# A change to a kernel

A Trainium2 kernel in raw Bass. Each change is traced through the code before it is run; then its result is given, and at the end why.

## The inputs

From the reference program:

~~~python
kernel_name = 'mk_gnn_ffn_d2_gnn_r16_5592f5'
~~~

The reference program's inputs, by name, type and shape:

~~~text
x: float32 [3125, 256]
src: int32 [103125]
dst: int32 [103125]
L0_gnn_W: float32 [4, 64, 256]
L0_gnn_att: float32 [4, 128]
L0_ffn_sW1: float32 [256, 256]
L0_ffn_sb1: float32 [256]
L0_ffn_sW2: float32 [256, 128]
L0_ffn_sb2: float32 [128]
L0_ffn_sW3: float32 [128, 256]
L0_ffn_sb3: float32 [256]
L0_ffn_eW1: float32 [4, 256, 128]
L0_ffn_eb1: float32 [4, 128]
L0_ffn_eW2: float32 [4, 128, 64]
L0_ffn_eb2: float32 [4, 64]
L0_ffn_eW3: float32 [4, 64, 256]
L0_ffn_eb3: float32 [4, 256]
L0_ffn_gW: float32 [256, 4]
L0_ffn_gb: float32 [4]
L1_gnn_W1: float32 [256, 256]
L1_gnn_b1: float32 [256]
L1_gnn_W2: float32 [256, 256]
L1_gnn_b2: float32 [256]
L1_gnn_a: float32 [1]
L1_ffn_attention_mask: float32 [8, 1, 1, 256]
L1_ffn_wr: float32 [256, 1]
L1_ffn_br: float32 [1]
L1_ffn_w1: float32 [256, 1024]
L1_ffn_b1: float32 [1024]
L1_ffn_w2: float32 [1024, 256]
L1_ffn_b2: float32 [256]
~~~

## The kernel

This version passes the check below. Parts that the changes do not touch are left out, as marked.

~~~python
import concourse.bass as bass
from concourse import mybir
from contextlib import ExitStack, contextmanager
FP32 = mybir.dt.float32
BF16 = mybir.dt.bfloat16
I32 = mybir.dt.int32
ALU = mybir.AluOpType
ACT = mybir.ActivationFunctionType
AXX = mybir.AxisListType.X
N = 3125
P = 125
T = N // P
U = 5
F = 256
KF = F // 128
HEADS = 4
DH = F // HEADS
E = 103125
ROW = E // P
# ... lines 20 to 27 left out
BIG = 1e30
BANKS = [(0, 1), (2, 3), (4,)]
# ... lines 30 to 35 stand in the diff
def scope(nc):
    with ExitStack() as ctx:
        sems = []
        def sb(name, shape, dt):
            return ctx.enter_context(nc.sbuf_tensor(name, shape, dt))
        def pb(name, shape, dt):
            return ctx.enter_context(nc.psum_tensor(name, shape, dt))
        def sem(name):
            sems.append(ctx.enter_context(nc.semaphore(name)))
            return sems[-1]
# ... lines 46 to 49 left out
                def _(sp):
                    for s in sems:
                        sp.sem_clear(s)
# ... lines 53 to 111 left out
def gat_project_phase(k):
    nc = k.nc
    v, a, t_ = nc.vector, nc.scalar, nc.tensor
    with scope(nc) as (sb, pb, sem):
        X = sb("x_in", [P, T, F], FP32)
        H = sb("h_batch", [P, U, F], FP32)
        HT = sb("hT_batch", [128, KF, QB], FP32)
# ... lines 119 to 126 left out
        eps = sb("eps", [P, 1], FP32)
# ... lines 128 to 134 stand in the diff
        x_loaded, w_loaded, att_loaded = sem("x_loaded"), sem("w_loaded"), sem("att_loaded")
        wt_psum, wt_ready = sem("wt_psum"), sem("wt_ready")
        stats_done, std_done = sem("stats_done"), sem("std_done")
# ... lines 138 to 145 stand in the diff
                sp.dma_start(X[:, :, :], k.x.rearrange("(t p) f -> p t f", p=P)).then_inc(x_loaded, 16)
                sp.dma_start(w_rows[:, :, :],
                             k.L0_gnn_W.rearrange("h o i -> (h o) i").rearrange("(q r) i -> r q i", r=128)).then_inc(w_loaded, 16)
                for j in range(2):
                    sp.dma_start(att_b[:, j, :, :],
                                 k.L0_gnn_att[:, j * DH:(j + 1) * DH].unsqueeze(0).to_broadcast([P, HEADS, DH])).then_inc(att_loaded, 16)
                with sp.Fori(0, U) as i:
                    sp.wait_ge(zs_ready, i + 1)
                    for u in range(U):
                        sp.dma_start(k.z_dram[:, bass.ds(i * U + u, 1), :, :].rearrange("h a p c -> p (a h) c"),
# ... lines 156 to 167 stand in the diff
                v.memset(z[:, :, :, :], 1.0)
                dve.sem_inc(z_free, 3)
                dve.wait_ge(x_loaded, 16)
                layernorm_stats(nc, dve, v, X, st, mv, MV)
# ... lines 172 to 196 left out
                normalize_batch(v, X, H, MV, rstd, 0, h_ready, t_ready, dve, True)
                with dve.Fori(1, U) as i:
                    normalize_batch(v, X, H, MV, rstd, i, h_ready, t_ready, dve, False)
# ... lines 200 to 205 stand in the diff
                act.wait_ge(wt_psum, 1)
                a.activation(wT[:, :, :], ps_w[:, :, :], ACT.Copy)
                a.drain().then_inc(wt_ready, 1)
                act.wait_ge(stats_done, 1)
                a.activation(std[:, :], MV[:, :, 1], ACT.Sqrt, bias=eps[:, 0:1])
# ... lines 211 to 217 stand in the diff
                pe.wait_ge(w_loaded, 16)
# ... lines 219 to 223 left out
                def products(i):
                    for b, tiles in enumerate(BANKS):
                        pe.wait_ge(ht_ready, 3 * i + b + 1)
                        pe.wait_ge(z_free, 3 * i + b + 1)
                        for s, u in enumerate(tiles):
                            for q in range(KF):
                                last = t_.matmul(ps_z[0:P, b, s * F:(s + 1) * F], HT[:, q, u * P:(u + 1) * P], wT[:, q, :],
                                                 start=(q == 0), stop=(q == KF - 1))
                        last.then_inc(z_ready, 1)
                transpose_batch(pe, t_, k, H, ps_t, h_ready, ht_ready, t_ready, 0, True)
                with pe.Fori(1, U) as i:
                    transpose_batch(pe, t_, k, H, ps_t, h_ready, ht_ready, t_ready, i, False)
# ... lines 236 to 242 stand in the diff
    NB = 2 * U
    with scope(nc) as (sb, pb, sem):
# ... lines 245 to 260 left out
        junk = sb("junk", [P, ROW], FP32)
# ... lines 262 to 264 left out
        rows = sb("rows", [P, NB, ROW], I32)
# ... lines 266 to 383 left out
            def _(pe):
                pe.wait_ge(heads_in, 1)
                t_.matmul(ps_h[0:P, 0:P], k.ones[0:P, 0:P], diag[:, :], start=True, stop=True)
                t_.matmul(ps_h[0:P, P:P + 1], k.ones[0:P, 0:P], nd[:, :], start=True, stop=True)
                t_.drain().then_inc(heads_psum, 1)
                pe.wait_ge(seg_ready, 1)
                t_.transpose(ps_h[0:1, 0:P], span1[:, :], k.ident[0:P, 0:P])
                t_.drain().then_inc(span_psum, 1)
                pe.wait_ge(cut_ready, 1)
                transpose_cuts(t_, k, rq, lo, ps_q, ps_l)
                t_.drain().then_inc(cut_psum, 1)
# ... lines 395 to 414 left out
    for cut, ps in ((k.rowG, ps_q), (k.colG, ps_l)):
# ... lines 416 to 422 left out
PAIR = [0, 1, 2, 0, 1]
# ... lines 424 to 429 stand in the diff
    with scope(nc) as (sb, pb, sem):
        M = 2 * U
        iota_rep = sb("iota_rep", [128, P, M], BF16)
        row_hot = sb("row_hot", [128, U, P, M], BF16)
# ... lines 434 to 452 stand in the diff
                            dve.wait_ge(hist_done, U * (i - 1) + u + 1)
                        for cut, hot in ((k.rowG, row_hot), (k.colG, col_hot)):
# ... lines 455 to 480 stand in the diff
                        act.wait_ge(blk_stored, 16 * (j + 1))
                        for u in range(U):
                            act.wait_ge(hist_done, U * i + u + 1)
                            for b, groups in enumerate(HB):
                                n = len(groups) * G
                                a.activation(
                                    blk[:, bass.ds(j % 2, 1), :, bass.ds(w * P + u * G * U + groups[0] * G, n)].rearrange("p a t d -> p (a t) d"),
# ... lines 488 to 494 stand in the diff
                            a.activation(tr[:, bass.ds(i % 2, 1), r * TQ * P:(r * TQ + n) * P].rearrange("p a c -> p (a c)"),
                                         ps_tr[0:P, r % 2, 0:n * P], ACT.Copy).then_inc(tr_done, 1)
            @block.tensor
            def _(pe):
                with pe.Fori(0, U) as j:
                    with pe.Fori(0, U) as w:
# ... lines 501 to 512 left out
                        for r in range(NTB):
                            pe.wait_ge(tr_done, NTB * i + r + 1 + (1 if r == 0 else 0))
                            for s in range(min(TQ, T - r * TQ)):
                                last = t_.matmul(ps_tr[0:P, r % 2, s * P:(s + 1) * P],
                                                 blk[:, bass.ds(j % 2, 1), r * TQ + s, bass.ds(w * P, P)].rearrange("p a d -> p (a d)"),
                                                 k.ident_bf[0:P, 0:P], start=True, stop=True)
                            last.then_inc(tr_psum, 1)
            @block.sync
# ... lines 521 to 530 stand in the diff
                                     tr[:, bass.ds(i % 2, 1), :].rearrange("p a s -> p (a s)")).then_inc(tr_stored, 16)
                    sp.wait_ge(blk_stored, 16 * j + 32)
                    sp.dma_start(k.counts[:, bass.ds(j * QB, QB)].rearrange("(t p) d -> p t d", p=P),
                                 blk[:, bass.ds(j % 2, 1), :, :].rearrange("p a t d -> p (a t) d")).then_inc(blk_stored, 16)
                sp.wait_ge(blk_stored, 16 * U + 32)
                sp.wait_ge(tr_stored, 16 * T + 32)
def more_windows_phase(k, r):
    nc = k.nc
    v, t_, g = nc.vector, nc.tensor, nc.gpsimd
# ... lines 540 to 583 left out
            def _(pe):
                pe.wait_ge(cut_ready, 1)
                transpose_cuts(t_, k, rq, lo, ps_q, ps_l)
                t_.drain().then_inc(cut_psum, 1)
# ... lines 588 to 594 left out
            def _(dve):
                nc.vector.memset(zero[:, :], 0.0)
                nc.vector.drain().then_inc(zero_set, 1)
            @block.sync
            def _(sp):
                sp.wait_ge(zero_set, 1)
                with sp.Fori(0, T) as t:
                    sp.dma_start(k.counts_low[bass.ds(t * P, P), :], zero[:, :]).then_inc(cleared, 16)
                sp.wait_ge(cleared, 16 * T)
def more_counts_phase(k):
    nc = k.nc
    v, t_ = nc.vector, nc.tensor
# ... lines 607 to 613 left out
        acc = sb("m_acc", [P, T, P], FP32)
        ps = pb("m_ps", [128, 2, 512], FP32)
# ... lines 616 to 620 left out
            def _(sp):
                sp.sem_inc(stored, 32)
                with sp.Fori(0, T) as i:
                    sp.wait_ge(stored, 32 * (i + 1))
                    sp.dma_start(high[:, :, :], tile(k.counts, i)).then_inc(in_done, 16)
                    sp.dma_start(low[:, :, :], tile(k.counts_low, i)).then_inc(in_done, 16)
                    sp.wait_ge(sum_done, i + 1)
                    sp.dma_start(tile(k.counts, i), high[:, :, :]).then_inc(stored, 16)
                    sp.dma_start(tile(k.counts_low, i), low[:, :, :]).then_inc(stored, 16)
                sp.wait_ge(stored, 32 * (T + 1))
# ... lines 631 to 655 left out
            def _(pe):
                with pe.Fori(0, T) as i:
                    for u in range(U):
                        pe.wait_ge(hot_done, U * i + u + 1)
                        for b, groups in enumerate(HB):
                            for s, gg in enumerate(groups):
                                for c in range(2):
                                    last = t_.matmul(ps[0:P, b, s * P:(s + 1) * P], col_hot[:, :, c * U + gg], row_hot[:, :, c * U + gg],
                                                     start=(c == 0), stop=(c == 1))
                        last.then_inc(hist_done, 1)
def transpose_counts_phase(k, name, counts, countsT, with_max):
    nc = k.nc
    v, t_ = nc.vector, nc.tensor
    with scope(nc) as (sb, pb, sem):
        tile = sb(name + "tile", [P, T, P], BF16)
        tr = sb(name + "tr", [P, N], BF16)
        absent = sb(name + "absent", [P, N], BF16)
# ... lines 673 to 683 stand in the diff
                    sp.wait_ge(tr_done, i + 1)
                    sp.dma_start(countsT[bass.ds(i * P, P), :], tr[:, :]).then_inc(stored, 16)
                sp.wait_ge(stored, 16 * (T + 1))
            @block.tensor
            def _(pe):
                with pe.Fori(0, T) as i:
                    pe.wait_ge(tile_in, 16 * (i + 1))
                    for t in range(T):
                        last = t_.matmul(ps[0:P, t // TQ, (t % TQ) * P:(t % TQ + 1) * P], tile[:, t, :], k.ident_bf[0:P, 0:P],
                                         start=True, stop=True)
# ... lines 694 to 699 stand in the diff
                        n = min(TQ, T - b * TQ)
                        v.tensor_copy(tr[:, b * TQ * P:(b * TQ + n) * P], ps[0:P, b, 0:n * P])
                    v.drain()
                    if with_max:
# ... lines 704 to 710 stand in the diff
                        v.drain()
                    v.nop().then_inc(tr_done, 1)
# ... lines 713 to 716 left out
def gat_attend_phase(k, name, planes):
# ... lines 718 to 739 stand in the diff
        row_in = sem(name + "row_in")
        cz_in = [sem(name + f"cz_in{s}") for s in range(RC)]
        exp_done, e2_free, w_done, pv_done = sem(name + "exp_done"), sem(name + "e2_free"), sem(name + "w_done"), sem(name + "pv_done")
        head_out, back_psum, back_out = sem(name + "head_out"), sem(name + "back_psum"), sem(name + "back_out")
        act_passed = sem(name + "act_passed")
# ... lines 745 to 870 left out
def gat_finish_phase(k):
    nc = k.nc
    v = nc.vector
    with scope(nc) as (sb, pb, sem):
        den = sb("den", [P, HEADS, T], FP32)
        x_in = sem("x_in_again")
        with nc.Block() as block:
            @block.sync
            def _(sp):
                sp.dma_start(k.X[:, :, :], k.x.rearrange("(t p) f -> p t f", p=P)).then_inc(x_in, 16)
            @block.vector
            def _(dve):
# ... lines 883 to 890 left out
                dve.wait_ge(x_in, 16)
                for h in range(HEADS):
# ... lines 893 to 898 stand in the diff
    return ap.rearrange("(p a) -> p a", a=1)
def moe_phase(k):
    nc = k.nc
    v, a, t_ = nc.vector, nc.scalar, nc.tensor
    X = k.X
# ... lines 904 to 907 left out
    with scope(nc) as (sb, pb, sem):
        H = sb("h_moe", [P, U, F], FP32)
        HT = sb("hT_moe", [128, KF, QB], FP32)
# ... lines 911 to 940 left out
        ps_t = pb("ps_tm", [128, 3, 512], FP32)
# ... lines 942 to 1063 left out
                def copies(i):
                    for b, tiles in enumerate(BANKS):
                        act.wait_ge(t_ready, 3 * i + b + 1)
                        n = len(tiles)
                        a.activation(HT[:, :, tiles[0] * P:(tiles[0] + n) * P].rearrange("p q (u c) -> p u q c", c=P),
                                     ps_t[:, b, 0:n * KF * P].rearrange("p (u q c) -> p u q c", u=n, c=P), ACT.Copy).then_inc(ht_ready, 1)
# ... lines 1070 to 1169 left out
    rows = R3[:, bass.ds(i * U, U), :]
# ... lines 1171 to 1182 left out
def conv_input_phase(k, name, weights, source, R3):
    nc = k.nc
    v, a, t_, g = nc.vector, nc.scalar, nc.tensor, nc.gpsimd
    X = k.X
    with scope(nc) as (sb, pb, sem):
        H = sb(name + "h", [P, U, F], FP32)
        HT = sb(name + "hT", [128, KF, QB], FP32)
        W = sb(name + "w", [128, KF, F], FP32)
        full = sb(name + "full", [P, U, F], FP32)
        rest = sb(name + "rest", [P, U, F], FP32)
# ... lines 1193 to 1198 left out
        ps_t = pb(name + "ps_t", [128, 3, 512], FP32)
# ... lines 1200 to 1204 left out
        full_done, hi_done, rest_done, mid_done = sem(name + "full"), sem(name + "hi"), sem(name + "rest_d"), sem(name + "mid")
        with nc.Block() as block:
            @block.sync
            def _(sp):
                sp.dma_start(W[:, :, :], weights.rearrange("(q i) o -> i q o", i=128)).then_inc(w_in, 16)
# ... lines 1210 to 1260 left out
                def copies(i, first):
                    for b, tiles in enumerate(BANKS):
                        act.wait_ge(t_ready, 3 * i + b + 1)
                        if not first:
                            act.wait_ge(z_ready, 3 * (i - 1) + b + 1)
                        n = len(tiles)
                        a.activation(HT[:, :, tiles[0] * P:(tiles[0] + n) * P].rearrange("p q (u c) -> p u q c", c=P),
                                     ps_t[:, b, 0:n * KF * P].rearrange("p (u q c) -> p u q c", u=n, c=P), ACT.Copy).then_inc(ht_ready, 1)
# ... lines 1269 to 1297 left out
    v, a, t_ = nc.vector, nc.scalar, nc.tensor
    X = k.X
# ... lines 1300 to 1302 left out
        full = sb(name + "full", [P, U, F], FP32)
        rest = sb(name + "rest", [P, U, F], FP32)
        num = sb(name + "num", [P, U], FP32)
        one = sb(name + "one", [P, U], FP32)
        inv = sb(name + "inv", [P, U], FP32)
        bias_b = sb(name + "bias", [P, F], FP32)
        slope = sb(name + "slope", [P, 1], FP32)
        ps = pb(name + "ps", [128, U, 512], FP32)
# ... lines 1311 to 1315 left out
            def _(sp):
                if kind != "edges":
                    sp.dma_start(bias_b[:, :], bias.unsqueeze(0).to_broadcast([P, F])).then_inc(b_in, 16)
                    sp.dma_start(slope[:, :], k.args["L1_gnn_a"].unsqueeze(0).to_broadcast([P, 1])).then_inc(b_in, 16)
                with sp.Fori(0, U) as i:
                    for s in range(NS):
                        sp.wait_ge(c_used, NS * i + s + 1)
                        sp.dma_start(ring[:, s % U, :, :],
                                     planes[s // U][(s % U) * QB:(s % U + 1) * QB, bass.ds(i * QB, QB)].rearrange("(t p) d -> p t d", p=P))\
                            .then_inc(c_in[s % U], 16)
# ... lines 1326 to 1383 left out
            def _(act):
                if kind == "edges":
                    split_parts_act(act, a, full, rest, out3, full_done, hi_done, rest_done, mid_done)
def ffn_phase(k):
    nc = k.nc
    v, a, t_ = nc.vector, nc.scalar, nc.tensor
    X, wr = k.X, k.args
# ... lines 1391 to 1393 left out
    with scope(nc) as (sb, pb, sem):
        H = sb("f_h", [P, U, F], FP32)
        HT = sb("f_hT", [128, KF, QB], FP32)
# ... lines 1397 to 1405 left out
        b2 = sb("f_b2", [P, F], FP32)
# ... lines 1407 to 1413 stand in the diff
        w_row = sb("f_w_row", [P, N], FP32)
        junk = sb("f_junk", [P, N], BF16)
        prod = sb("f_prod", [P, U, F], FP32)
        before = sb("f_before", [P, P], FP32)
# ... lines 1418 to 1421 left out
        ps_t = pb("f_ps_t", [128, 3, 512], FP32)
# ... lines 1423 to 1449 left out
            def _(pool):
                nc.gpsimd.affine_select(out=before[:, :], in_=k.ones[0:P, 0:P], compare_op=ALU.is_gt, fill=0.0, base=0,
                                        pattern=[[-1, P]], channel_multiplier=1)
                nc.gpsimd.drain().then_inc(tri_done, 1)
# ... lines 1454 to 1522 left out
                def copies(i):
                    for b, tiles in enumerate(BANKS):
                        act.wait_ge(t_ready, 3 * i + b + 1)
                        n = len(tiles)
                        a.activation(HT[:, :, tiles[0] * P:(tiles[0] + n) * P].rearrange("p q (u c) -> p u q c", c=P),
                                     ps_t[:, b, 0:n * KF * P].rearrange("p (u q c) -> p u q c", u=n, c=P), ACT.Copy).then_inc(ht_ready, 1)
# ... lines 1529 to 1586 left out
def enter_branch(nc):
    for engine in (nc.sync, nc.gpsimd, nc.vector, nc.scalar, nc.tensor):
        engine.nop()
def program(nc, **args):
# ... lines 1591 to 1595 left out
    def dram(name, shape, dt):
# ... lines 1597 to 1602 stand in the diff
    k.counts = dram("counts", [N, N], BF16)
    k.countsT = dram("countsT", [N, N], BF16)
    k.counts_low = dram("counts_low", [N, N], BF16)
    k.countsT_low = dram("countsT_low", [N, N], BF16)
    with scope(nc) as (sb, pb, sem):
        k.rows_in, k.win_in, k.more_in = sem("rows_in"), sem("win_in"), sem("more_in")
        k.ident = sb("ident", [128, 128], FP32)
        k.ident_bf = sb("ident_bf", [128, 128], BF16)
        k.ones = sb("ones", [128, 128], FP32)
        k.iota_row = sb("iota_row", [128, P], BF16)
        k.es = sb("es", [P, T, HEADS], FP32)
        k.ed = sb("ed", [P, T, HEADS], FP32)
        k.mx = sb("mx", [P, T, HEADS], FP32)
        k.base = sb("base_seg", [P, U], FP32)
# ... lines 1617 to 1638 stand in the diff
            conv_step_phase(k, name + "1e_", counts, k.pa, "edges", out3=k.pb)
            conv_step_phase(k, name + "1n_", countsT, k.pb, "hidden", bias=k.args["L1_gnn_b1"], target=hidden)
            conv_input_phase(k, name + "2i_", k.args["L1_gnn_W2"], hidden, k.pb)
# ... lines 1642 to 1660 stand in the diff
            with nc.Else():
                enter_branch(nc)
                convolutions("one", [k.counts], [k.countsT])
# ... lines 1664 to 1669 left out
def kernel(**inputs):
# ... lines 1671 to 1676 left out
    for name in _INS:
        a = _np.ascontiguousarray(inputs[name])
        arrays[f"in_{name}_dram"] = a
        args[name] = nc.dram_tensor(f"in_{name}_dram", a.shape, _mybir.dt.from_np(a.dtype), kind="ExternalInput").ap()
    args["out"] = nc.dram_tensor("out_0_dram", (3125, 256), _mybir.dt.float32, kind="ExternalOutput").ap()
# ... lines 1682 to 1684 left out
~~~

## The check

Each version is built for the chip and then run in the instruction-level simulator with its race detector on. The run must end, and the outputs must be finite and agree with the reference within bounds. A version can fail by a data race, a semaphore race, a deadlock, NaN or inf, wrong values, a read of memory that it has not written, or a refusal by the build. The simulator fills memory that was never written with NaN and refuses most reads of bytes that still belong to an earlier tile.

## Change 1, to the kernel above

~~~diff
--- before.py
+++ after.py
@@ -30,6 +30,11 @@
 QB = U * P
 X3 = 770
 PART = [(0, 257), (258, 256), (514, 256)]
+D1 = DH + 1
+W3 = 3 * D1
+ARENA = T * HEADS * 2 * W3
+WIDE = 30.0
+MASK_SCALE = 2.0 ** 80
 class Env:
     pass
 @contextmanager
@@ -128,7 +133,13 @@
         z = sb("z_batch", [P, U, HEADS, DH + 1], FP32)
         prod = sb("prod", [P, U, 2, HEADS, DH], FP32)
         ered = sb("ered", [P, U, 2, HEADS], FP32)
-        esT = sb("esT", [HEADS * T, P], FP32)
+        esT = sb("esT", [HEADS * T, 2, P], FP32)
+        ends = sb("es_ends", [P, 2, HEADS], FP32)
+        ends8 = sb("es_ends8", [2 * HEADS, 1], FP32)
+        diag8 = sb("es_diag8", [2 * HEADS, 2 * HEADS], FP32)
+        limits = sb("es_limits", [P, 2, HEADS], FP32)
+        wide = sb("es_wide", [P, HEADS], FP32)
+        wide1 = sb("es_wide1", [P, 1], FP32)
         ps_t = pb("ps_t", [128, 3, 512], FP32)
         ps_z = pb("ps_z", [128, 3, 512], FP32)
         ps_w = pb("ps_w", [128, KF, F], FP32)
@@ -138,8 +149,8 @@
         h_ready, t_ready, ht_ready = sem("h_ready"), sem("t_ready"), sem("ht_ready")
         z_ready, z_free = sem("z_ready"), sem("z_free")
         zs_ready, zs_free = sem("zs_ready"), sem("zs_free")
-        es_done, esT_psum, esT_done, es_stored, es_loaded = (sem("es_done"), sem("esT_psum"), sem("esT_done"),
-                                                             sem("es_stored"), sem("es_loaded"))
+        es_done, esT_psum, esT_done, es_stored = sem("es_done"), sem("esT_psum"), sem("esT_done"), sem("es_stored")
+        ends_done, ends_psum, diag_done, limits_psum = sem("ends_done"), sem("ends_psum"), sem("diag_done"), sem("limits_psum")
         with nc.Block() as block:
             @block.sync
             def _(sp):
@@ -156,12 +167,9 @@
                                      z[:, u, :, :]).then_inc(zs_free, 16)
                 sp.wait_ge(zs_free, 16 * (T + U))
                 sp.wait_ge(esT_done, 1)
-                sp.dma_start(k.es_dram[:, :, :].rearrange("t h p -> (t h) p"), esT[:, :]).then_inc(es_stored, 16)
-                sp.wait_ge(es_stored, 16)
-                for h in range(HEADS):
-                    sp.dma_start(k.es_row[:, h, :].rearrange("q (t p) -> q t p", p=P),
-                                 k.es_dram[:, h, :].unsqueeze(0).to_broadcast([P, T, P])).then_inc(es_loaded, 16)
-                sp.wait_ge(es_loaded, 16 * HEADS)
+                for j, rows in enumerate((k.es_dram, k.ed_dram)):
+                    sp.dma_start(rows.rearrange("t h p -> (t h) p"), esT[:, j, :]).then_inc(es_stored, 16)
+                sp.wait_ge(es_stored, 32)
             @block.vector
             def _(dve):
                 v.memset(eps[:, :], EPS)
@@ -200,6 +208,28 @@
                     logits(i - 1)
                 logits(U - 1)
                 v.nop().then_inc(es_done, 1)
+                v.tensor_reduce(out=ends[:, 0, :], in_=k.es[:, :, :].rearrange("p t h -> p h t"), axis=AXX, op=ALU.max)
+                v.tensor_reduce(out=ends[:, 1, :], in_=k.es[:, :, :].rearrange("p t h -> p h t"), axis=AXX, op=ALU.min)
+                v.drain()
+                v.tensor_scalar(ends[:, 1, :], ends[:, 1, :], -1.0, None, ALU.mult)
+                v.drain().then_inc(ends_done, 1)
+                dve.wait_ge(ends_psum, 1)
+                v.tensor_reduce(out=ends8[:, :], in_=ps_w[0:2 * HEADS, 0, 0:P], axis=AXX, op=ALU.max)
+                v.drain()
+                v.tensor_scalar(diag8[:, :], k.ident[0:2 * HEADS, 0:2 * HEADS], ends8[:, 0:1], None, ALU.mult)
+                v.drain().then_inc(diag_done, 1)
+                dve.wait_ge(limits_psum, 1)
+                v.tensor_copy(limits[:, :, :].rearrange("p j h -> p (j h)"), ps_w[0:P, 0, 0:2 * HEADS])
+                v.drain()
+                v.tensor_copy(k.top[:, :], limits[:, 0, :])
+                v.tensor_tensor(out=wide[:, :], in0=limits[:, 0, :], in1=limits[:, 1, :], op=ALU.add)
+                v.drain()
+                v.tensor_reduce(out=wide1[:, :], in_=wide[:, :], axis=AXX, op=ALU.max)
+                v.drain()
+                v.tensor_scalar(wide1[:, :], wide1[:, :], WIDE, 2.0, ALU.is_gt, ALU.mult)
+                v.drain()
+                v.tensor_tensor(out=k.rounds[0:1, :], in0=k.rounds[0:1, :], in1=wide1[0:1, :], op=ALU.max)
+                v.drain()
             @block.scalar
             def _(act):
                 act.sem_inc(zs_free, 16 * U)
@@ -211,7 +241,7 @@
                 a.drain().then_inc(std_done, 1)
                 copy_transposed(act, a, ps_t, HT, t_ready, z_ready, ht_ready)
                 act.wait_ge(esT_psum, 1)
-                a.activation(esT[:, :], ps_t[0:HEADS * T, 0, 0:P], ACT.Copy)
+                a.activation(esT[:, :, :].rearrange("r j p -> r (j p)"), ps_t[0:HEADS * T, 0, 0:2 * P], ACT.Copy)
                 a.drain().then_inc(esT_done, 1)
             @block.tensor
             def _(pe):
@@ -236,7 +266,14 @@
                     products(i - 1)
                 products(U - 1)
                 pe.wait_ge(es_done, 1)
-                t_.transpose(ps_t[0:HEADS * T, 0, 0:P], k.es[:, :, :].rearrange("p t h -> p (t h)"), k.ident[0:P, 0:P]).then_inc(esT_psum, 1)
+                t_.transpose(ps_t[0:HEADS * T, 0, 0:P], k.es[:, :, :].rearrange("p t h -> p (t h)"), k.ident[0:P, 0:P])
+                t_.transpose(ps_t[0:HEADS * T, 0, P:2 * P], k.ed[:, :, :].rearrange("p t h -> p (t h)"), k.ident[0:P, 0:P]).then_inc(esT_psum, 1)
+                pe.wait_ge(ends_done, 1)
+                t_.transpose(ps_w[0:2 * HEADS, 0, 0:P], ends[:, :, :].rearrange("p j h -> p (j h)"), k.ident[0:P, 0:P])
+                t_.drain().then_inc(ends_psum, 1)
+                pe.wait_ge(diag_done, 1)
+                t_.matmul(ps_w[0:P, 0, 0:2 * HEADS], k.ones[0:2 * HEADS, 0:P], diag8[:, :], start=True, stop=True)
+                t_.drain().then_inc(limits_psum, 1)
 def edge_windows_phase(k):
     nc = k.nc
     v, a, t_, g = nc.vector, nc.scalar, nc.tensor, nc.gpsimd
@@ -424,6 +461,8 @@
 BACK = [2, 2, 5, 3, 3]
 TQ = 4
 NTB = (T + TQ - 1) // TQ
+def zparts(k):
+    return k.arena[:, :].rearrange("p (t h e c d) -> p t h e c d", t=T, h=HEADS, e=2, c=3)
 def count_phase(k):
     nc = k.nc
     v, a, t_ = nc.vector, nc.scalar, nc.tensor
@@ -434,19 +473,39 @@
         col_hot = sb("col_hot", [128, U, P, M], BF16)
         blk = sb("blk", [P, 2, T, QB], BF16)
         tr = sb("tr", [P, 2, N], BF16)
-        absent = sb("absent", [P, N], BF16)
-        junk = sb("junk_max", [P, N], BF16)
-        mx1 = sb("mx1", [P, HEADS], FP32)
+        u_dst = sb("u_dst", [P, T, HEADS], FP32)
+        m_dst = sb("m_dst", [P, T, HEADS], FP32)
+        src_exp = sb("src_exp", [P, T, HEADS, 2], FP32)
+        z = sb("z_tile_in", [P, 2, HEADS, D1], FP32)
+        zc = sb("z_tile_now", [P, HEADS, D1], FP32)
+        ex = sb("src_exp_now", [P, HEADS, 2], FP32)
+        part = sb("z_part", [P, 3, HEADS, 2, D1], BF16)
+        full = sb("z_full", [P, HEADS, 2, D1], FP32)
+        rest = sb("z_rest", [P, HEADS, 2, D1], FP32)
         ps = pb("ps_hist", [128, 3, 2, 512], FP32)
         ps_tr = pb("ps_tr", [128, 2, 512], FP32)
         hot_done, hist_done, blk_done = sem("hot_done"), sem("hist_done"), sem("blk_done")
         tr_psum, tr_done = sem("tr_psum"), sem("tr_done")
-        blk_stored, tr_stored, max_done = sem("blk_stored"), sem("tr_stored"), sem("max_done")
+        blk_stored, tr_stored = sem("blk_stored"), sem("tr_stored")
+        terms_done, exps_done, z_in, z_read = sem("terms_done"), sem("exps_done"), sem("z_in"), sem("z_read")
         with nc.Block() as block:
             @block.vector
             def _(dve):
                 v.tensor_copy(iota_rep[:, :, :], k.iota_row[:, :].unsqueeze(2).to_broadcast([128, P, M]))
                 v.drain()
+                top_b = k.top[:, :].unsqueeze(1).to_broadcast([P, T, HEADS])
+                v.tensor_tensor(out=src_exp[:, :, :, 0], in0=k.es[:, :, :], in1=top_b, op=ALU.subtract)
+                v.tensor_tensor(out=u_dst[:, :, :], in0=k.ed[:, :, :], in1=top_b, op=ALU.add)
+                v.tensor_scalar(k.es_mask[:, :, :], k.es[:, :, :], MASK_SCALE, None, ALU.mult)
+                v.drain()
+                v.tensor_scalar(src_exp[:, :, :, 1], src_exp[:, :, :, 0], 0.01, None, ALU.mult)
+                v.tensor_scalar(k.dst_exp[:, :, :, 1], u_dst[:, :, :], 0.01, None, ALU.mult)
+                v.drain()
+                v.tensor_tensor(out=m_dst[:, :, :], in0=u_dst[:, :, :], in1=k.dst_exp[:, :, :, 1], op=ALU.max)
+                v.drain()
+                v.tensor_tensor(out=k.dst_exp[:, :, :, 0], in0=u_dst[:, :, :], in1=m_dst[:, :, :], op=ALU.subtract)
+                v.tensor_tensor(out=k.dst_exp[:, :, :, 1], in0=k.dst_exp[:, :, :, 1], in1=m_dst[:, :, :], op=ALU.subtract)
+                v.drain().then_inc(terms_done, 1)
                 def hots(i, first):
                     for u in range(U):
                         if not first:
@@ -455,26 +514,40 @@
                             v.tensor_tensor(out=hot[:, u, :, :], in0=iota_rep[:, :, :],
                                             in1=cut[:, bass.ds(i * U + u, 1), :].to_broadcast([128, P, M]),
                                             op=ALU.is_equal).then_inc(hot_done, 1)
-                def maxima(t):
-                    dve.wait_ge(tr_done, NTB * (t + 1) + 2)
-                    v.tensor_scalar(absent[:, :], tr[:, bass.ds(t % 2, 1), :].rearrange("p a n -> p (a n)"), 0.0, -BIG,
-                                    ALU.is_equal, ALU.mult)
-                    v.drain()
-                    for h in range(HEADS):
-                        v.tensor_tensor_reduce(out=junk[:, :], in0=k.es_row[:, h, :], in1=absent[:, :], scale=1.0,
-                                               scalar=-3e38, op0=ALU.add, op1=ALU.max, accum_out=mx1[:, h:h + 1])
-                        v.drain()
-                    v.tensor_copy(k.mx[:, bass.ds(t, 1), :].rearrange("p a h -> p (a h)"), mx1[:, :])
-                    v.drain().then_inc(max_done, 1)
                 hots(0, True)
                 with dve.Fori(1, T) as i:
                     hots(i, False)
-                    maxima(i - 1)
-                maxima(T - 1)
+            @block.gpsimd
+            def _(pool):
+                g = nc.gpsimd
+                pool.wait_ge(exps_done, 1)
+                with pool.Fori(0, T) as t:
+                    pool.wait_ge(z_in, 16 * (t + 1))
+                    g.tensor_copy(zc[:, :, :], z[:, bass.ds(t % 2, 1), :, :].rearrange("p a h c -> p (a h) c"))
+                    g.tensor_copy(ex[:, :, :], src_exp[:, bass.ds(t, 1), :, :].rearrange("p a h e -> p (a h) e"))
+                    g.drain().then_inc(z_read, 1)
+                    for e in range(2):
+                        g.tensor_tensor(out=full[:, :, e, :], in0=zc[:, :, :], in1=ex[:, :, e:e + 1].to_broadcast([P, HEADS, D1]), op=ALU.mult)
+                    g.drain()
+                    g.tensor_copy(part[:, 0], full[:, :, :, :])
+                    g.drain()
+                    g.tensor_tensor(out=rest[:, :, :, :], in0=full[:, :, :, :], in1=part[:, 0], op=ALU.subtract)
+                    g.drain()
+                    g.tensor_copy(part[:, 1], rest[:, :, :, :])
+                    g.drain()
+                    g.tensor_tensor(out=part[:, 2], in0=rest[:, :, :, :], in1=part[:, 1], op=ALU.subtract)
+                    g.drain()
+                    for c in range(3):
+                        g.tensor_copy(zparts(k)[:, bass.ds(t, 1), :, :, c, :].rearrange("p a h e c -> p (a h) e c"), part[:, c])
+                    g.drain()
             @block.scalar
             def _(act):
                 act.sem_inc(tr_done, 2)
                 act.sem_inc(blk_done, U)
+                act.wait_ge(terms_done, 1)
+                a.activation(src_exp[:, :, :, :], src_exp[:, :, :, :], ACT.Exp)
+                a.activation(k.dst_exp[:, :, :, :], k.dst_exp[:, :, :, :], ACT.Exp)
+                a.drain().then_inc(exps_done, 1)
                 with act.Fori(0, U) as j:
                     with act.Fori(0, U) as w:
                         i = j * U + w
@@ -488,7 +561,6 @@
                                     ps[0:P, PAIR[u], b, 0:n * T].rearrange("p (d t) -> p t d", t=T), ACT.Copy)
                             a.drain().then_inc(blk_done, 1)
                         act.wait_ge(tr_stored, 16 * (i + 1))
-                        act.wait_ge(max_done, i + 1)
                         for r in range(NTB):
                             n = min(TQ, T - r * TQ)
                             act.wait_ge(tr_psum, NTB * i + r + 1)
@@ -521,10 +593,13 @@
             def _(sp):
                 sp.sem_inc(blk_stored, 32)
                 sp.sem_inc(tr_stored, 32)
-                sp.sem_inc(max_done, 2)
+                sp.sem_inc(z_read, 2)
                 with sp.Fori(0, U) as j:
                     with sp.Fori(0, U) as w:
                         i = j * U + w
+                        sp.wait_ge(z_read, i + 1)
+                        sp.dma_start(z[:, bass.ds(i % 2, 1), :, :].rearrange("p a h c -> p (a h) c"),
+                                     k.z_dram[:, bass.ds(i, 1), :, :].rearrange("h a p c -> p (a h) c")).then_inc(z_in, 16)
                         sp.wait_ge(tr_done, NTB * (i + 1) + 2)
                         sp.wait_ge(tr_stored, 16 * i + 32)
                         sp.dma_start(k.countsT.rearrange("(t p) s -> t p s", p=P)[bass.ds(i, 1), :, :].rearrange("a p s -> (a p) s"),
@@ -673,11 +748,17 @@
         junk = sb(name + "junk", [P, N], BF16)
         mx1 = sb(name + "mx1", [P, HEADS], FP32)
         ps = pb(name + "ps", [128, NTB, 512], FP32)
+        es_row = k.arena[0:P, 0:2 * HEADS * N].bitcast(FP32).rearrange("p (h n) -> p h n", h=HEADS)
         tile_in, tr_psum, tr_done, stored = sem(name + "tile_in"), sem(name + "psum"), sem(name + "done"), sem(name + "stored")
+        es_loaded = sem(name + "es_loaded")
         with nc.Block() as block:
             @block.sync
             def _(sp):
                 sp.sem_inc(stored, 16)
+                if with_max:
+                    for h in range(HEADS):
+                        sp.dma_start(es_row[:, h, :].rearrange("q (t p) -> q t p", p=P),
+                                     k.es_dram[:, h, :].unsqueeze(0).to_broadcast([P, T, P])).then_inc(es_loaded, 16)
                 with sp.Fori(0, T) as i:
                     sp.wait_ge(stored, 16 * (i + 1))
                     sp.dma_start(tile[:, :, :], counts.rearrange("(t p) d -> p t d", p=P)[:, :, bass.ds(i * P, P)]).then_inc(tile_in, 16)
@@ -694,6 +775,8 @@
                     last.then_inc(tr_psum, 1)
             @block.vector
             def _(dve):
+                if with_max:
+                    dve.wait_ge(es_loaded, 16 * HEADS)
                 with dve.Fori(0, T) as i:
                     dve.wait_ge(tr_psum, i + 1)
                     for b in range(NTB):
@@ -704,7 +787,7 @@
                         v.tensor_scalar(absent[:, :], tr[:, :], 0.0, -BIG, ALU.is_equal, ALU.mult)
                         v.drain()
                         for h in range(HEADS):
-                            v.tensor_tensor_reduce(out=junk[:, :], in0=k.es_row[:, h, :], in1=absent[:, :], scale=1.0,
+                            v.tensor_tensor_reduce(out=junk[:, :], in0=es_row[:, h, :], in1=absent[:, :], scale=1.0,
                                                    scalar=-3e38, op0=ALU.add, op1=ALU.max, accum_out=mx1[:, h:h + 1])
                             v.drain()
                         v.tensor_copy(k.mx[:, bass.ds(i, 1), :].rearrange("p a h -> p (a h)"), mx1[:, :])
@@ -718,22 +801,21 @@
     nc = k.nc
     v, a, t_ = nc.vector, nc.scalar, nc.tensor
     TT = T * len(planes)
-    RC, R1, R2 = 3, 3, 2
+    RC, R1, R2 = 2, 3, 2
     NC = (N + 511) // 512
     NR = (T + 6) // 7
-    D1 = DH + 1
     with scope(nc) as (sb, pb, sem):
         ec = sb(name + "edge_max", [P, T, HEADS], FP32)
         has = sb(name + "has_edge", [P, T, HEADS], FP32)
         rows = sb(name + "row_terms", [P, 2, HEADS, T], FP32)
         rowsT = sb(name + "row_termsT", [HEADS * T, 2, P], FP32)
         es_now = sb(name + "es_now", [P, 2, T], FP32)
-        row_b = sb(name + "row_b", [P, 2, 2, N], FP32)
-        cnt = sb(name + "cnt", [P, RC, N], BF16)
+        row_b = k.arena[0:P, 0:8 * N].bitcast(FP32).rearrange("p (r j n) -> p r j n", r=2, j=2)
+        cnt = k.arena[0:P, 10 * N:(10 + RC) * N].rearrange("p (r n) -> p r n", r=RC)
         zt = sb(name + "z_tile", [P, RC, D1], FP32)
         e1 = sb(name + "exp_full", [P, R1, N], FP32)
         e2 = sb(name + "exp_slope", [P, R2, N], FP32)
-        sums = sb(name + "head_sums", [D1, N], FP32)
+        sums = k.arena[0:D1, 8 * N:10 * N].bitcast(FP32)
         ps = pb(name + "ps_sums", [128, NC, 512], FP32)
         ps_t = pb(name + "ps_back", [128, 512], FP32)
         rows_ready, rows_psum, rowsT_ready, rows_stored = sem(name + "rows_ready"), sem(name + "rows_psum"), sem(name + "rowsT_ready"), sem(name + "rows_stored")
@@ -893,6 +975,149 @@
                     v.tensor_tensor(out=k.X[:, :, h * DH:(h + 1) * DH], in0=k.X[:, :, h * DH:(h + 1) * DH],
                                     in1=k.acc[:, h, :, 0:DH], op=ALU.add)
                 v.drain()
+def gat_separable_phase(k):
+    nc = k.nc
+    v, a, t_, g = nc.vector, nc.scalar, nc.tensor, nc.gpsimd
+    R = U
+    BANK = ((0, 1, 2, 3, 4), (5, 6, 7, 3, 4))
+    OUT = (3, 4, 0, 1, 2)
+    with scope(nc) as (sb, pb, sem):
+        cnt = sb("cnt_block", [P, T, QB], BF16)
+        ed_b = sb("ed_rows", [P, 2, HEADS, QB], FP32)
+        kinds = sb("kinds", [P, R, 2, QB], BF16)
+        sums = sb("set_sums", [P, U, 2, 3, D1], FP32)
+        tot = sb("set_tot", [P, U, 2, D1], FP32)
+        dst_now = sb("dst_now", [P, U, 2], FP32)
+        num = sb("set_num", [P, U, D1], FP32)
+        x_now = sb("set_x", [P, U, DH], FP32)
+        den = sb("set_den", [P, U, 1], FP32)
+        ps = pb("ps_sets", [128, 8, 512], FP32)
+        x_in = sem("x_in_again")
+        cnt_in = [sem(f"cnt_in{i}") for i in range(U)]
+        ed_in = sem("ed_in")
+        mask_done, kinds_done, pv_done = sem("mask_done"), sem("kinds_done"), sem("pv_done")
+        copied, combined, act_passed = sem("set_copied"), sem("set_combined"), sem("act_passed")
+        num_done, den_done = sem("num_done"), sem("den_done")
+        SETS = U * HEADS
+        with nc.Block() as block:
+            @block.sync
+            def _(sp):
+                sp.sem_inc(pv_done, U * R)
+                sp.sem_inc(copied, 2 * U)
+                sp.sem_inc(combined, 1)
+                sp.sem_inc(kinds_done, T)
+                sp.sem_inc(ed_in, 16)
+                sp.dma_start(k.X[:, :, :], k.x.rearrange("(t p) f -> p t f", p=P)).then_inc(x_in, 16)
+                with sp.Fori(0, U) as j:
+                    sp.wait_ge(ed_in, 16 * HEADS * j + 16)
+                    for h in range(HEADS):
+                        sp.dma_start(ed_b[:, bass.ds(j % 2, 1), h, :].rearrange("q a (t p) -> q (a t) p", p=P),
+                                     k.ed_dram[bass.ds(j * U, U), h, :].unsqueeze(0).to_broadcast([P, U, P])).then_inc(ed_in, 16)
+                    for i in range(U):
+                        sp.wait_ge(kinds_done, HEADS * T * j + (i + 1) * U)
+                        sp.dma_start(cnt[:, i * U:(i + 1) * U, :],
+                                     k.counts.rearrange("(t p) d -> p t d", p=P)[:, i * U:(i + 1) * U, bass.ds(j * QB, QB)]).then_inc(cnt_in[i], 16)
+            @block.scalar
+            def _(act):
+                def mask(q, i, s):
+                    act.wait_ge(pv_done, U * (T * q + U * i + s + 1))
+                    act.sem_inc(act_passed, 1)
+                    a.activation(kinds[:, s, 0, :], ed_b[:, bass.ds((q // HEADS) % 2, 1), bass.ds(q % HEADS, 1), :].rearrange("p a h d -> p (a h d)"),
+                                 ACT.Relu, scale=MASK_SCALE,
+                                 bias=k.es_mask[:, bass.ds(U * i + s, 1), bass.ds(q % HEADS, 1)].rearrange("p a h -> p (a h)")).then_inc(mask_done, 1)
+                def copies(q, half):
+                    act.wait_ge(combined, q + 1)
+                    for u in OUT:
+                        act.wait_ge(pv_done, U * (T * (q + 1) - 1) + u + 1 + U * R)
+                        a.activation(sums[:, u, :, :, :].rearrange("p e c d -> p (e c d)"), ps[0:P, BANK[half][u], 0:2 * W3],
+                                     ACT.Copy).then_inc(copied, 1)
+                def masks(q, half, first):
+                    act.wait_ge(ed_in, 16 * HEADS * (q // HEADS + 1) + 16)
+                    for s in range(U):
+                        if s == U - 1 and not first:
+                            copies(q - 1, 1 - half)
+                        mask(q, 0, s)
+                    with act.Fori(1, U) as i:
+                        for s in range(U):
+                            mask(q, i, s)
+                masks(0, 0, True)
+                with act.Fori(0, SETS // 2 - 1) as r:
+                    masks(2 * r + 1, 1, False)
+                    masks(2 * r + 2, 0, False)
+                masks(SETS - 1, 1, False)
+                copies(SETS - 1, 1)
+            @block.vector
+            def _(dve):
+                def set_kinds(q, first):
+                    for i in range(U):
+                        dve.wait_ge(cnt_in[i], 16 * (q // HEADS + 1))
+                        if i == 1 and not first:
+                            reciprocals(q - 1)
+                        for slots in ((0, 1), (2, 3), (4,)):
+                            for s in slots:
+                                dve.wait_ge(mask_done, T * q + U * i + s + 1)
+                                v.tensor_tensor(out=kinds[:, s, 0, :], in0=kinds[:, s, 0, :], in1=cnt[:, U * i + s, :], op=ALU.min)
+                            v.drain()
+                            for s in slots:
+                                v.tensor_tensor(out=kinds[:, s, 1, :], in0=cnt[:, U * i + s, :], in1=kinds[:, s, 0, :],
+                                                op=ALU.subtract).then_inc(kinds_done, 1)
+                def reciprocals(q):
+                    dve.wait_ge(num_done, q + 1)
+                    v.tensor_scalar(den[:, :, :], num[:, :, DH:D1], 1e-16, None, ALU.max)
+                    v.drain()
+                    v.reciprocal(den[:, :, :], den[:, :, :])
+                    v.drain().then_inc(den_done, 1)
+                set_kinds(0, True)
+                with dve.Fori(1, SETS) as q:
+                    set_kinds(q, False)
+                reciprocals(SETS - 1)
+            @block.tensor
+            def _(pe):
+                parts = zparts(k)
+                def group(q, h, half, i, first, final):
+                    for s in range(U):
+                        pe.wait_ge(kinds_done, T * q + U * i + s + 1 + T)
+                        for u in range(U):
+                            if first and s == 0:
+                                pe.wait_ge(copied, 5 * q + OUT.index(u) + 1 + (U if u >= 3 else 0))
+                            for e in range(2):
+                                last = t_.matmul(ps[0:P, BANK[half][u], e * W3:(e + 1) * W3], kinds[:, s, e, u * P:(u + 1) * P],
+                                                 parts[:, bass.ds(U * i + s, 1), bass.ds(h, 1), e, :, :].rearrange("p a h c d -> p (a h c d)"),
+                                                 start=(first and s == 0), stop=(final and s == U - 1))
+                            last.then_inc(pv_done, 1)
+                with pe.Fori(0, U) as j:
+                    with pe.Fori(0, HEADS // 2) as r:
+                        for half in range(2):
+                            h = 2 * r + half
+                            q = HEADS * j + h
+                            group(q, h, half, 0, True, False)
+                            with pe.Fori(1, U - 1) as i:
+                                group(q, h, half, i, False, False)
+                            group(q, h, half, U - 1, False, True)
+            @block.gpsimd
+            def _(pool):
+                pool.wait_ge(x_in, 16)
+                with pool.Fori(0, U) as j:
+                    with pool.Fori(0, HEADS) as h:
+                        pool.wait_ge(copied, U * (HEADS * j + h + 1) + 2 * U)
+                        g.tensor_tensor(out=tot[:, :, :, :], in0=sums[:, :, :, 1, :], in1=sums[:, :, :, 2, :], op=ALU.add)
+                        g.tensor_copy(dst_now[:, :, :], k.dst_exp[:, bass.ds(U * j, U), bass.ds(h, 1), :].rearrange("p t h e -> p t (h e)"))
+                        g.drain()
+                        g.tensor_tensor(out=tot[:, :, :, :], in0=tot[:, :, :, :], in1=sums[:, :, :, 0, :], op=ALU.add)
+                        g.drain().then_inc(combined, 1)
+                        g.tensor_tensor(out=tot[:, :, :, :], in0=tot[:, :, :, :], in1=dst_now[:, :, :].unsqueeze(3).to_broadcast([P, U, 2, D1]), op=ALU.mult)
+                        g.drain()
+                        g.tensor_tensor(out=num[:, :, :], in0=tot[:, :, 0, :], in1=tot[:, :, 1, :], op=ALU.add)
+                        g.drain().then_inc(num_done, 1)
+                        pool.wait_ge(den_done, HEADS * j + h + 1)
+                        g.tensor_tensor(out=num[:, :, 0:DH], in0=num[:, :, 0:DH], in1=den[:, :, :].to_broadcast([P, U, DH]), op=ALU.mult)
+                        g.drain()
+                        g.tensor_copy(x_now[:, :, :], k.X[:, bass.ds(U * j, U), bass.ds(h * DH, DH)])
+                        g.drain()
+                        g.tensor_tensor(out=num[:, :, 0:DH], in0=num[:, :, 0:DH], in1=x_now[:, :, :], op=ALU.add)
+                        g.drain()
+                        g.tensor_copy(k.X[:, bass.ds(U * j, U), bass.ds(h * DH, DH)], num[:, :, 0:DH])
+                        g.drain()
 HALF = (QB + 1) // 2
 HALVES = [(0, HALF), (HALF, QB - HALF)]
 def column(ap):
@@ -1407,7 +1632,7 @@
         wr_b = sb("f_wr", [P, F], FP32)
         br_b = sb("f_br", [P, 1], FP32)
         A = sb("f_a", [128, HB8, QB], FP32)
-        Y = sb("f_y", [P, T, F], FP32)
+        Y = k.arena[0:P, 0:2 * T * F].bitcast(FP32).rearrange("p (t f) -> p t f", t=T)
         wt5 = sb("f_wt5", [P, U], FP32)
         wt = sb("f_wt", [P, T], FP32)
         wtT = sb("f_wtT", [T, P], FP32)
@@ -1597,6 +1822,7 @@
         return nc.dram_tensor(name, shape, dt, kind="Internal").ap()
     k.z_dram = dram("z_dram", [HEADS, T, P, DH + 1], FP32)
     k.es_dram = dram("es_dram", [T, HEADS, P], FP32)
+    k.ed_dram = dram("ed_dram", [T, HEADS, P], FP32)
     k.key_dram = dram("key_dram", [SROWS, SEG], FP32)
     k.rows_dram = dram("rows_dram", [2, HEADS, T, P], FP32)
     k.wt_dram = dram("wt_dram", [T, P], FP32)
@@ -1617,22 +1843,15 @@
         k.rounds = sb("rounds", [1, 1], I32)
         k.rowG = sb("rowG", [128, NG // U, 2 * U], BF16)
         k.colG = sb("colG", [128, NG // U, 2 * U], BF16)
+        k.top = sb("es_top", [P, HEADS], FP32)
+        k.es_mask = sb("es_mask", [P, T, HEADS], FP32)
+        k.dst_exp = sb("dst_exp", [P, T, HEADS, 2], FP32)
+        k.arena = sb("arena", [P, ARENA], BF16)
         setup_phase(k)
         edge_windows_phase(k)
+        gat_project_phase(k)
         rounds = nc.values_load(k.rounds[0:1, 0:1], min_val=1, max_val=(SROWS * SEG) // WIN)
-        with nc.sbuf_tensor("es_row", [P, HEADS, N], FP32) as es_row:
-            k.es_row = es_row
-            gat_project_phase(k)
-            count_phase(k)
-            with nc.If_cmp(rounds.val, 2, "IS_GE"):
-                enter_branch(nc)
-                clear_low_phase(k)
-                with nc.Fori(1, rounds) as r:
-                    more_windows_phase(k, r)
-                    more_counts_phase(k)
-                transpose_counts_phase(k, "th_", k.counts, k.countsT, True)
-                transpose_counts_phase(k, "tl_", k.counts_low, k.countsT_low, False)
-            nc.end_all_ifs()
+        count_phase(k)
         def convolutions(name, counts, countsT):
             hidden = k.pa[:, :, :].bitcast(FP32)
             conv_input_phase(k, name + "1i_", k.args["L1_gnn_W1"], None, k.pa)
@@ -1642,19 +1861,25 @@
             conv_step_phase(k, name + "2e_", counts, k.pb, "edges", out3=k.pa)
             conv_step_phase(k, name + "2n_", countsT, k.pa, "last", bias=k.args["L1_gnn_b2"])
         k.X = sb("X", [P, T, F], FP32)
-        with nc.sbuf_tensor("gat_sums", [P, HEADS, T, DH + 1], FP32) as acc:
-            k.acc = acc
-            with nc.If_cmp(rounds.val, 2, "IS_GE"):
-                enter_branch(nc)
+        with nc.If_cmp(rounds.val, 2, "IS_GE"):
+            enter_branch(nc)
+            clear_low_phase(k)
+            with nc.Fori(1, rounds) as r:
+                more_windows_phase(k, r)
+                more_counts_phase(k)
+            transpose_counts_phase(k, "th_", k.counts, k.countsT, True)
+            transpose_counts_phase(k, "tl_", k.counts_low, k.countsT_low, False)
+            with nc.sbuf_tensor("gat_sums", [P, HEADS, T, DH + 1], FP32) as acc:
+                k.acc = acc
                 gat_attend_phase(k, "two_", [k.counts, k.counts_low])
-            with nc.Else():
-                enter_branch(nc)
-                gat_attend_phase(k, "one_", [k.counts])
-            nc.end_all_ifs()
-            gat_finish_phase(k)
+                gat_finish_phase(k)
+        with nc.Else():
+            enter_branch(nc)
+            gat_separable_phase(k)
+        nc.end_all_ifs()
         moe_phase(k)
-        with nc.sbuf_tensor("LNX", [P, T, F], FP32) as k.LNX, nc.sbuf_tensor("parts_a", [P, T, X3], BF16) as k.pa, \
-                nc.sbuf_tensor("parts_b", [P, T, X3], BF16) as k.pb:
+        k.pa, k.pb = (k.arena[:, n * T * X3:(n + 1) * T * X3].rearrange("p (t c) -> p t c", t=T) for n in range(2))
+        with nc.sbuf_tensor("LNX", [P, T, F], FP32) as k.LNX:
             with nc.If_cmp(rounds.val, 2, "IS_GE"):
                 enter_branch(nc)
                 convolutions("two", [k.counts, k.counts_low], [k.countsT, k.countsT_low])
~~~

### Trace

1. Hunks in order.
   - Constants: D1=65, W3=195, ARENA=25·4·2·195=39000 bf16 elements, which is 78000 bytes per partition.
   - Project phase: adds `ends`, `ends8`, `diag8`, `limits`, `wide`, `wide1`, a second transpose into `ps_t` bank 0, reuse of `ps_w`, and semaphores `ends_done`, `ends_psum`, `diag_done`, `limits_psum`. It stores `ed_dram`, and `es_row` goes.
   - Count phase: removes `maxima` and `max_done`. Adds exponent terms, a GpSimd loop filling the arena, a two-slot `z`, and `z_in`, `z_read`, `terms_done`, `exps_done`.
   - Transpose and attend phases: `es_row`, `row_b`, `cnt`, `sums` become arena views; RC becomes 2.
   - `gat_separable_phase` is new, with eight PSUM banks.
   - FFN: `Y` becomes an arena view.
   - Program: order of phases, arena views for `pa` and `pb`, branches rearranged.

2. Do the arena views fit? `row_b` takes 0:25000, `sums` 25000:31250, `cnt` 31250:37500. `es_row` takes 25000, `Y` 12800, and `pa` plus `pb` 2·25·770=38500. All are at most 39000 and mutually disjoint where live together. The `zparts` contents are consumed before `moe_phase`.

3. Project tail. Is `ps_w` overwritten while ACT reads it? ACT's `wT` copy drains into `wt_ready`, and the products that use `wT` come before `es_done`. PE writes the transpose of `ends`, drains, and increments `ends_psum`; DVE reads [8,125] and drains into `diag_done`; PE then writes 125×8. Each turn is closed by a wait. The ones-times-diagonal product puts max(es) and max(-es) on every partition. `k.top` is drained before the end. `k.rounds` has been written by `edge_windows_phase` and is loaded after the project phase, so the new maximum is seen. Whether the last `logits` is drained before the new reductions is in omitted lines.

4. `esT`: both transposes write columns 0:125 and 125:250 of bank 0, and the second increments `esT_psum`. TensorE matmuls complete in order, so one increment covers both. `act.wait_ge(esT_psum, 1)` closes the read, and SP waits 32 for both stores.

5. Count-phase waits removed with `max_done`: DVE no longer reads `tr`, so ACT needs only `tr_stored`, which it still waits for. `terms_done` and `exps_done` order DVE, ACT and Pool.

6. The `z` stream: SP issues `.then_inc(z_in, 16)` after `sp.wait_ge(z_read, i + 1)`, with z_read starting at 2.
   - i=0 needs 1, slot 0. i=1 needs 2, slot 1. Both are met by the initial value alone.
   - i=2 needs 3, so Pool must have read tile 0. At i=24 it needs 25, so 23 tiles read. Slot reuse is right.
   - Is load 0 complete before load 1 is issued? SP's waits between them are `tr_done` ≥ 7·1+2=9 and `tr_stored` ≥ 32. The first comes from ACT and PE working on counts, the second from SP's own initial value. Neither depends on load 0 or on Pool. So loads 0 and 1 may be in flight together.

7. Pool waits `pool.wait_ge(z_in, 16 * (t + 1))`; for t=0 that is 16. With both loads unfinished, 16 can be made of increments from either. The Trainium skill's DMA page says a semaphore shared by two DMAs in flight can reach the count before the first has landed, and that completion is not FIFO for an issuing engine. In a middle trip, t=10 needs 176; load 11 may be issued once z_read is 12, meaning tile 9 read, again with load 10 unfinished. Nothing printed removes the ambiguity.

8. Is that sharing habitual here? `tr_stored` is serialised by `sp.wait_ge(tr_stored, 16 * i + 32)` before each next store, `blk_stored` likewise, and `tile_in` through `stored`. `c_in` and `cnt_in` are arrays, one per slot. `ed_in` waits for a whole batch of four before the next. Of the streams named here, `z_in` alone lacks both forms.

9. Pool arithmetic: each dependent step has a drain, and `part`, `full`, `rest` are in SBUF. `z_read` is incremented after the drained copy out of `z`. These close.

10. Separable phase handshakes. `pv_done` starts at 25; mask (q=0, i=1, s=0) waits 30, which is PE's five matmul groups on slot 0. `copied` starts at 10; q=1 bank 3 waits 5+0+1+5=11, the first copy of q=0. For q=2, u=0, it waits 13, the third copy of q=0, which is u=0. `combined` protects `sums`; `num_done` and `den_done` alternate. SP's reload for j=1, i=0 waits 105, meaning 80 real increments, through chunk 0 of q=3. These agree.

11. Accumulation flags: 
`for e in range(2): ... start=(first and s == 0)`. 
Both halves, columns 0:195 and 195:390, are in one bank. At s=0 e=0 starts and sets its bits, then e=1 starts. The skill's PSUM page says a start clears the bits of the whole 2 KiB bank in the written quadrants. At s=1, e=0 has start False with clear bits, so it overwrites. Source tile 0 is lost for the e=0 half, in every set. On a chip this would yield finite wrong values.

12. Ranking: the shared `z_in` is met in the count phase and is an ordering fault independent of timing, so a race detector should reach it first. The start flags give wrong sums on a chip, later in the kernel. The forecast is failure by a semaphore race on `z_in`, with wrong values as the alternative should the detector take SP's loads as ordered.

Verdict before the run: it fails with a semaphore race (chance of passing: 9 in 100).

### Result

The version failed with a semaphore race.

~~~text
SemaphoreRace: SP (I-1789) increments semaphore 147:z_in from 16 to 32 and is not ordered after Pool (I-18310)'s wait for it >= 16, which can be met by SP (I-1789) (incremented it to 16) and also by this update: on hardware the wait may pass after either.
~~~

## Trying a fix

Steps 6 and 7 found it: SP's second z load lifts `z_in` from 16 to 32 unordered with Pool's wait for 16. SP must await each load before issuing the next. The patch also cures step 11: e=1's start clears the bits of e=0's sums.

~~~diff
--- before.py
+++ after.py
@@ -601,4 +601,5 @@
                         sp.dma_start(z[:, bass.ds(i % 2, 1), :, :].rearrange("p a h c -> p (a h) c"),
                                      k.z_dram[:, bass.ds(i, 1), :, :].rearrange("h a p c -> p (a h) c")).then_inc(z_in, 16)
+                        sp.wait_ge(z_in, 16 * (i + 1))
                         sp.wait_ge(tr_done, NTB * (i + 1) + 2)
                         sp.wait_ge(tr_stored, 16 * i + 32)
@@ -1084,5 +1085,5 @@
                                 last = t_.matmul(ps[0:P, BANK[half][u], e * W3:(e + 1) * W3], kinds[:, s, e, u * P:(u + 1) * P],
                                                  parts[:, bass.ds(U * i + s, 1), bass.ds(h, 1), e, :, :].rearrange("p a h c d -> p (a h c d)"),
-                                                 start=(first and s == 0), stop=(final and s == U - 1))
+                                                 start=(first and s == 0 and e == 0), stop=(final and s == U - 1))
                             last.then_inc(pv_done, 1)
                 with pe.Fori(0, U) as j:
~~~

Load i + 1 now follows the full count of load i, so its increment is ordered after those that Pool's wait counted. SP's new wait depends only on its own DMA, so it adds no cycle. With one start per bank, e=1 finds clear bits, overwrites once and then adds; e=0 keeps its first tile. No space changes. The separable phase has not run yet, so a fault in its handshakes or left-out lines remains the main risk. Chance of passing: 74 in 100.

The patched version stopped with an error in the simulator.

~~~text
RuntimeError: I-7446: start=False matmul into ps_sets outside an open accumulation group in that PSUM bank (none started, already stopped, or the data belongs to another group): missing start=True?
~~~

### A second try, on top of the first

The `z_in` cure held, since the run got past the count phase to `ps_sets`; the second half of the first patch fell short. I-7446 is a start=False matmul that finds no open group owning its data. The message names no columns. One place fits. At the last tile, e=0's `stop` comes before e=1's final matmul in that bank. Restoring e=1's own start would bring step 11's loss back. A repair needs one group that spans 0:390 and stays open until e=1's final product. A zero product over all 390 columns opens each bank, every e product adds with neither flag, and a zero product closes it, so that place is covered.

~~~diff
--- before.py
+++ after.py
@@ -993,4 +993,5 @@
         x_now = sb("set_x", [P, U, DH], FP32)
         den = sb("set_den", [P, U, 1], FP32)
+        blank = sb("set_blank", [P, 2 * W3], BF16)
         ps = pb("ps_sets", [128, 8, 512], FP32)
         x_in = sem("x_in_again")
@@ -1000,4 +1001,5 @@
         copied, combined, act_passed = sem("set_copied"), sem("set_combined"), sem("act_passed")
         num_done, den_done = sem("num_done"), sem("den_done")
+        blank_done = sem("blank_done")
         SETS = U * HEADS
         with nc.Block() as block:
@@ -1069,4 +1071,6 @@
                     v.reciprocal(den[:, :, :], den[:, :, :])
                     v.drain().then_inc(den_done, 1)
+                v.memset(blank[:, :], 0.0)
+                v.drain().then_inc(blank_done, 1)
                 set_kinds(0, True)
                 with dve.Fori(1, SETS) as q:
@@ -1076,4 +1080,5 @@
             def _(pe):
                 parts = zparts(k)
+                pe.wait_ge(blank_done, 1)
                 def group(q, h, half, i, first, final):
                     for s in range(U):
@@ -1082,8 +1087,11 @@
                             if first and s == 0:
                                 pe.wait_ge(copied, 5 * q + OUT.index(u) + 1 + (U if u >= 3 else 0))
+                                t_.matmul(ps[0:P, BANK[half][u], 0:2 * W3], blank[:, 0:P], blank[:, :], start=True, stop=False)
                             for e in range(2):
                                 last = t_.matmul(ps[0:P, BANK[half][u], e * W3:(e + 1) * W3], kinds[:, s, e, u * P:(u + 1) * P],
                                                  parts[:, bass.ds(U * i + s, 1), bass.ds(h, 1), e, :, :].rearrange("p a h c d -> p (a h c d)"),
-                                                 start=(first and s == 0 and e == 0), stop=(final and s == U - 1))
+                                                 start=False, stop=False)
+                            if final and s == U - 1:
+                                last = t_.matmul(ps[0:P, BANK[half][u], 0:2 * W3], blank[:, 0:P], blank[:, :], start=False, stop=True)
                             last.then_inc(pv_done, 1)
                 with pe.Fori(0, U) as j:
~~~

Each bank now holds one group whose start, sums and stop share columns 0:390, opened only after the `copied` wait, so neither half can clear or close the other. `pv_done` keeps one increment per u and s. `blank` adds 780 bytes per partition and one semaphore; DVE fills it before PE's first product. The rest of the separable phase and the rearranged later phases have not been proven by a run. Chance of passing: 77 in 100.

The patched version passed the check.

The run confirms that the `z_in` wait and the opened-and-closed bank groups pass together (not run on a chip). Both faults are cured, but neither hunk was run alone. Loads into `z` no longer overlap each other, and zero products are added. "A repair needs one group that spans 0:390" is too strong for the chip: a start clears the whole bank's bits and `stop` has no effect there, so the first patch's flags already give the right sums. Against those flags the zero products only satisfy the simulator's rule about groups. "SP must await each load before issuing the next" is too strong as well: one semaphore for each slot of `z` would also make Pool's count unambiguous.

## Why change 1 failed

The rule is on the Trainium skill's DMA page: two DMAs in flight on one semaphore can fill a count before the first has landed, since each engine posts its own part. Before the change the count phase had no `z` stream, and its `blk_stored` and `tr_stored` stores were serialised by waits. By that page a chip is exposed too: Pool could copy a tile only partly landed. The counts work between the loads makes that unlikely; not run.

The second fault's rule is on the skill's PSUM page: a start clears the written-bits of the whole 2 KiB bank in the quadrants it writes, so two sums kept open in one bank cannot both start. The first patch's single start meets that, but it left e=0's `stop` ahead of e=1's last product. The simulator refuses a start=False product into a stopped group, or onto data that belongs to another group. The message does not tell which of these I-7446 met, but the flags leave only e=0's early `stop`, and the second try covers it.

The trace in hindsight. Steps 6 and 7 decided it: initial credit 2, loads needing 1 and 2, Pool waiting for 16. The message names exactly that first trip. The middle trip (t=10 needs 176; load 11 needs `z_read` 12, so 10 tiles read) recounts right but is not run.

Step 3 leaves the last `logits` drain to left-out lines and says so. Step 8's "`z_in` alone lacks both forms" covers semaphores whose lines are partly left out.

Step 11's second fault, the start flag on both halves of one bank, follows from the skill's PSUM page. No run reached it as written: the change as first run stopped earlier, and both tries altered the flags. The patched version no longer has it, since one zero product opens each bank and another closes it.

To carry over. When a change adds a two-slot DMA stream counted by one semaphore, run the first two loads against the initial credit: if the second load's increment is ordered neither after the consumer's first wait nor after the first load's full count, the count is ambiguous even though slot reuse is right. When two sums share one PSUM bank, trace both the start and the stop across the pair.
